# Gated cross-attention plus top-4 expert block in raw Bass: four engine streams driven by one stage schedule, hand-placed semaphores, eight fixed PSUM banks, split float32r matmuls

A Trainium2 kernel in raw Bass, reviewed for correctness before it was run.

## The reference

~~~python
import numpy as np
import jax
import jax.numpy as jnp
def _softmax(x, axis=-1):
    return jax.nn.softmax(x, axis=axis)
def _gelu(x):
    return jax.nn.gelu(x, approximate=True)
def _silu(x):
    return jax.nn.silu(x)
def _sigmoid(x):
    return jax.nn.sigmoid(x)
def _layernorm(x, axis=-1, eps=1e-05):
    m = jnp.mean(x, axis=axis, keepdims=True)
    v = jnp.var(x, axis=axis, keepdims=True)
    return (x - m) / jnp.sqrt(v + eps)
def _scatter_add(tgt, idx, src, axis=0):
    return tgt.at[idx].add(src)
def _segment_sum(src, seg, n):
    return jax.ops.segment_sum(src, seg, n)
kernel_name = 'mk_flamingo_gated_d1_seqx_r8_a73513'
def setup_inputs(seed: int=0):
    np.random.seed(seed)
    _w = jnp.asarray
    def _rec_inputs():
        import jax
        import jax.numpy as jnp
        _rk = jax.random.key(seed)
        x = -0.0005146 + 1 * jax.random.normal(jax.random.fold_in(_rk, 1), (4, 256, 128), jnp.float32)
        _lenS = 256 - jax.random.randint(jax.random.fold_in(_rk, 7), (4,), 0, max(1, 256 // 4) + 1, jnp.int32)
        _lenS2 = 256 - jax.random.randint(jax.random.fold_in(_rk, 8), (4,), 0, max(1, 256 // 4) + 1, jnp.int32)
        _ctx_768P = jax.random.normal(jax.random.fold_in(_rk, 11), (4, 16, 96), jnp.float32)
        _ctx_768c = jax.random.dirichlet(jax.random.fold_in(_rk, 511), 0.3 * jnp.ones((16,), jnp.float32), (4, 256))
        _ctx_768t = jnp.einsum('bsk,bkd->bsd', _ctx_768c, _ctx_768P)
        _ctx_768t = _ctx_768t * jax.lax.rsqrt(jnp.mean(jnp.square(_ctx_768t)) + 1e-12) * 0.953939
        ctx_768 = -0.00040386 + 0.999972 * (_ctx_768t + 0.3 * jax.random.normal(jax.random.fold_in(_rk, 611), (4, 256, 96), jnp.float32))
        _validS = jnp.arange(256)[None, :] < _lenS[:, None]
        _validS2 = jnp.arange(256)[None, :] < _lenS2[:, None]
        _causal = jnp.tril(jnp.ones((256, 256), dtype=bool))
        mask_BxS2_bk0 = jnp.logical_not(jnp.broadcast_to(_validS2[:, :], (4, 256)))
        _g = jax.random.normal(jax.random.fold_in(_rk, 9001), (2, 1), jnp.float32)
        _g = jnp.sign(_g) * jnp.maximum(jnp.abs(_g), 1.0) + (_g == 0) * 1.0
        g_xattn = _g[0]
        g_ffn = _g[1]
        return (x, ctx_768, mask_BxS2_bk0, g_xattn, g_ffn)
    x, ctx_768, mask_BxS2_bk0, g_xattn, g_ffn = _rec_inputs()
    def _L0_xattn_setup():
        import jax, jax.numpy as jnp
        import numpy as np
        DIM_IN, DIM_LAT, DIM_HEAD = (96, 128, 64)
        INNER = max(DIM_LAT, DIM_IN)
        HEADS = INNER // DIM_HEAD
        SCALE = DIM_HEAD ** (-0.5)
        RMS_EPS = 1e-08
        LN_EPS = 1e-05
        def layernorm(x, g, b):
            mu = jnp.mean(x, axis=-1, keepdims=True)
            var = jnp.mean((x - mu) ** 2, axis=-1, keepdims=True)
            return (x - mu) * jax.lax.rsqrt(var + LN_EPS) * g + b
        def rmsnorm(x, gamma):
            norm = jnp.sqrt(jnp.sum(x * x, axis=-1, keepdims=True)) * x.shape[-1] ** (-0.5)
            return x / jnp.maximum(norm, RMS_EPS) * gamma
        key = jax.random.key(seed)
        ks = jax.random.split(key, 12)
        b, n, m = (4, 512, 64)
        x = jax.random.normal(ks[0], (b, n, DIM_IN), jnp.float32)
        latents = jax.random.normal(ks[1], (b, m, DIM_LAT), jnp.float32)
        mask = jax.random.randint(ks[2], (b, n), 0, 2).astype(bool)
        s = lambda k, sh, fan: jax.random.normal(k, sh, jnp.float32) * fan ** (-0.5)
        return {'x': x, 'latents': latents, 'mask': mask, 'ln_x_g': jnp.ones((DIM_IN,), jnp.float32), 'ln_x_b': jnp.zeros((DIM_IN,), jnp.float32), 'ln_l_g': jnp.ones((DIM_LAT,), jnp.float32), 'ln_l_b': jnp.zeros((DIM_LAT,), jnp.float32), 'qn_g': jnp.ones((DIM_HEAD,), jnp.float32), 'kn_g': jnp.ones((DIM_HEAD,), jnp.float32), 'Wq': s(ks[3], (INNER, DIM_LAT), DIM_LAT), 'Wkv': s(ks[4], (2 * INNER, DIM_IN), DIM_IN), 'Wlkv': s(ks[5], (2 * INNER, DIM_LAT), DIM_LAT), 'Wo': s(ks[6], (DIM_LAT, INNER), INNER), 'bo': jnp.zeros((DIM_LAT,), jnp.float32)}
    _L0_xattn_all = _L0_xattn_setup()
    _L0_xattn_in = {k: v for k, v in _L0_xattn_all.items() if k in ('ln_x_g', 'ln_x_b', 'ln_l_g', 'ln_l_b', 'qn_g', 'kn_g', 'Wq', 'Wkv', 'Wlkv', 'Wo', 'bo')}
    del _L0_xattn_all
    def _L0_ffn_setup():
        import jax, jax.numpy as jnp
        import numpy as np
        DMODEL = 128
        N_EXPERTS = 32
        EXPERT_SIZE = 64
        N_HEADS = 4
        WEIGHT_SCALE = 1.0
        key = jax.random.key(seed)
        k0, k1, k2, k3 = jax.random.split(key, 4)
        x = jax.random.normal(k0, (2, 256, DMODEL), dtype=jnp.float32)
        expert_sel = jax.random.normal(k1, (N_EXPERTS, DMODEL), dtype=jnp.float32) * DMODEL ** (-0.5)
        keys = jax.random.normal(k2, (N_EXPERTS, DMODEL, EXPERT_SIZE), dtype=jnp.float32) * DMODEL ** (-0.5)
        values = jax.random.normal(k3, (N_EXPERTS, EXPERT_SIZE, DMODEL), dtype=jnp.float32) * (N_EXPERTS * EXPERT_SIZE) ** (-0.5)
        return {'x': x, 'expert_sel': expert_sel, 'keys': keys, 'values': values}
    _L0_ffn_all = _L0_ffn_setup()
    _L0_ffn_in = {k: v for k, v in _L0_ffn_all.items() if k in ('expert_sel', 'keys', 'values')}
    del _L0_ffn_all
    return {'x': x, 'ctx_768': ctx_768, 'mask_BxS2_bk0': mask_BxS2_bk0, 'g_xattn': g_xattn, 'g_ffn': g_ffn, 'L0_xattn_ln_x_g': _L0_xattn_in['ln_x_g'], 'L0_xattn_ln_x_b': _L0_xattn_in['ln_x_b'], 'L0_xattn_ln_l_g': _L0_xattn_in['ln_l_g'], 'L0_xattn_ln_l_b': _L0_xattn_in['ln_l_b'], 'L0_xattn_qn_g': _L0_xattn_in['qn_g'], 'L0_xattn_kn_g': _L0_xattn_in['kn_g'], 'L0_xattn_Wq': _L0_xattn_in['Wq'], 'L0_xattn_Wkv': _L0_xattn_in['Wkv'], 'L0_xattn_Wlkv': _L0_xattn_in['Wlkv'], 'L0_xattn_Wo': _L0_xattn_in['Wo'], 'L0_xattn_bo': _L0_xattn_in['bo'], 'L0_ffn_expert_sel': _L0_ffn_in['expert_sel'], 'L0_ffn_keys': _L0_ffn_in['keys'], 'L0_ffn_values': _L0_ffn_in['values']}
def reference(x, ctx_768, mask_BxS2_bk0, g_xattn, g_ffn, L0_xattn_ln_x_g, L0_xattn_ln_x_b, L0_xattn_ln_l_g, L0_xattn_ln_l_b, L0_xattn_qn_g, L0_xattn_kn_g, L0_xattn_Wq, L0_xattn_Wkv, L0_xattn_Wlkv, L0_xattn_Wo, L0_xattn_bo, L0_ffn_expert_sel, L0_ffn_keys, L0_ffn_values):
    import jax
    import jax.numpy as jnp
    def _L0_xattn_ref(x, latents, mask, ln_x_g, ln_x_b, ln_l_g, ln_l_b, qn_g, kn_g, Wq, Wkv, Wlkv, Wo, bo):
        import jax, jax.numpy as jnp
        import numpy as np
        DIM_IN, DIM_LAT, DIM_HEAD = (96, 128, 64)
        INNER = max(DIM_LAT, DIM_IN)
        HEADS = INNER // DIM_HEAD
        SCALE = DIM_HEAD ** (-0.5)
        RMS_EPS = 1e-08
        LN_EPS = 1e-05
        def layernorm(x, g, b):
            mu = jnp.mean(x, axis=-1, keepdims=True)
            var = jnp.mean((x - mu) ** 2, axis=-1, keepdims=True)
            return (x - mu) * jax.lax.rsqrt(var + LN_EPS) * g + b
        def rmsnorm(x, gamma):
            norm = jnp.sqrt(jnp.sum(x * x, axis=-1, keepdims=True)) * x.shape[-1] ** (-0.5)
            return x / jnp.maximum(norm, RMS_EPS) * gamma
        b, n, _ = x.shape
        m = latents.shape[1]
        xn = layernorm(x, ln_x_g, ln_x_b)
        ln = layernorm(latents, ln_l_g, ln_l_b)
        q = ln @ Wq.T
        kv = jnp.concatenate([xn @ Wkv.T, ln @ Wlkv.T], axis=1)
        k, v = (kv[..., :INNER], kv[..., INNER:])
        split_heads = lambda t: t.reshape(t.shape[0], t.shape[1], HEADS, DIM_HEAD).transpose(0, 2, 1, 3)
        q, k, v = (split_heads(q), split_heads(k), split_heads(v))
        qn = rmsnorm(q, qn_g) * SCALE
        kn = rmsnorm(k, kn_g)
        attn = jnp.einsum('bhid,bhjd->bhij', qn, kn)
        full_mask = jnp.pad(mask, ((0, 0), (0, m)), constant_values=True)
        attn = jnp.where(full_mask[:, None, None, :], attn, -jnp.finfo(attn.dtype).max)
        attn = jax.nn.softmax(attn, axis=-1)
        out = jnp.einsum('bhij,bhjd->bhid', attn, v)
        out = out.transpose(0, 2, 1, 3).reshape(b, m, INNER)
        return out @ Wo.T + bo
    def _L0_ffn_ref(x, expert_sel, keys, values):
        import jax, jax.numpy as jnp
        import numpy as np
        DMODEL = 128
        N_EXPERTS = 32
        EXPERT_SIZE = 64
        N_HEADS = 4
        WEIGHT_SCALE = 1.0
        B, S, D = x.shape
        xt = x.reshape(-1, D)
        N = xt.shape[0]
        sel_logits = jnp.einsum('nd,ed->ne', xt, expert_sel)
        gates = jax.nn.sigmoid(sel_logits)
        sel_val, sel_idx = jax.lax.top_k(gates, N_HEADS)
        gate_full = jnp.zeros_like(gates).at[jnp.arange(N)[:, None], sel_idx].set(sel_val)
        scores = jax.nn.relu(jnp.einsum('nd,edf->nef', xt, keys))
        scores = scores * gate_full[:, :, None]
        out = jnp.einsum('nef,efv->nv', scores, values)
        return out.reshape(B, S, -1)
    x = x + jnp.tanh(g_xattn[0]) * _L0_xattn_ref(ctx_768, _layernorm(x, axis=-1), mask_BxS2_bk0, L0_xattn_ln_x_g, L0_xattn_ln_x_b, L0_xattn_ln_l_g, L0_xattn_ln_l_b, L0_xattn_qn_g, L0_xattn_kn_g, L0_xattn_Wq, L0_xattn_Wkv, L0_xattn_Wlkv, L0_xattn_Wo, L0_xattn_bo)
    x = x + jnp.tanh(g_ffn[0]) * _L0_ffn_ref(_layernorm(x, axis=-1), L0_ffn_expert_sel, L0_ffn_keys, L0_ffn_values)
    return x
_drawn_inputs = setup_inputs
def setup_inputs(seed=0):
    import zlib
    import numpy as np
    out = dict(_drawn_inputs(seed))
    spreads = {'L0_xattn_ln_x_g': (1.0, 0.6),
     'L0_xattn_ln_x_b': (0.0, 0.382),
     'L0_xattn_ln_l_g': (1.0, 0.2),
     'L0_xattn_ln_l_b': (0.0, 0.1),
     'L0_xattn_qn_g': (1.0, 0.2),
     'L0_xattn_kn_g': (1.0, 0.2),
     'L0_xattn_bo': (0.0, 0.1)}
    factors = {}
    for name, (base, spread) in spreads.items():
        noise = np.random.default_rng([zlib.crc32(name.encode()), seed]).standard_normal(out[name].shape)
        drawn = base * np.exp(spread * noise) if base else spread * noise
        out[name] = jnp.asarray(drawn.astype(out[name].dtype))
    for name, factor in factors.items():
        out[name] = (out[name] * factor).astype(out[name].dtype)
    return out
~~~

## The kernel

A first version; none has passed the check yet.

The kernel computes the whole block on one core: both layer norms, cross-attention with normalised queries and keys, and the gated top-4 expert layer. The four batches run in two halves, so that the experts of the first half interleave with the attention of the second. Precision-critical products use hi/lo float32r pairs. The softmax shift and mask enter PSUM through a small bf16 matmul, and gates reach the expert layout as three bf16 parts through an expansion matrix. Every engine but sync walks the same `SCHEDULE`, with one semaphore per kind of event.

~~~python
from contextlib import ExitStack
import numpy as np
import concourse.bass as bass
from concourse import mybir
P = 128
ALU = mybir.AluOpType
ACT = mybir.ActivationFunctionType
F32 = mybir.dt.float32
F32R = mybir.dt.float32r
BF16 = mybir.dt.bfloat16
U8 = mybir.dt.uint8
B, S, D, DC = 4, 256, 128, 96
HEADS, DH = 2, 64
E, F = 32, 64
TOP = 4
SH = 97
EC = E * F // P
NT = B * S // P
BT = S // P
KT = 2 * BT
HALF = 2
HB = B // HALF
HT = NT // HALF
HN = HT * P
G = 6
GR = G - HEADS
NR = KT * HEADS + BT * HEADS
LN_EPS = 1e-5
RMS_EPS = 1e-8
BIG = 2.0 ** 100
SATURATED = 16.6355323
SENTINEL = -3.0e38
TAKEN = -1.0e38
WOA = D + 1
A_LAT, A_CTX = 0, G * DH
A_VEC = A_CTX + 4 * DH
V_LG, V_LB, V_CG, V_CB, V_QG, V_KG, V_GX, V_GF = range(8)
A_COLS = A_VEC + 8
B_WO, B_SEL = 0, HEADS * WOA
B_COLS = B_SEL + E
def schedule():
    def attention(h):
        yield ("norm_in", h)
        yield ("turn_in", h)
        yield ("project", h)
        yield ("norm_qk", h)
        yield ("turn_qk", h)
        yield ("row_max", h)
        yield ("turn_max", h)
        pairs = [(b, a) for b in range(HB * h, HB * h + HB) for a in range(HEADS)]
        for n, (b, a) in enumerate(pairs):
            yield ("weights", (b, a))
            if n:
                yield ("attend", pairs[n - 1])
            if n >= HEADS and n % HEADS == 0:
                yield ("out_proj", b - 1)
        yield ("attend", pairs[-1])
        yield ("out_proj", pairs[-1][0])
        yield ("norm_mid", h)
        yield ("turn_mid", h)
        yield ("select", h)
        yield ("turn_gates", h)
    def experts(h):
        for c in range(EC):
            yield ("up", (h, c))
            if c:
                yield ("down", (h, c - 1))
        yield ("down", (h, EC - 1))
        yield ("finish", h)
    first, second = list(attention(0)), list(attention(1))
    fill = list(experts(0))
    order = first
    while second or fill:
        order += fill[:1] + second[:1]
        fill, second = fill[1:], second[1:]
    return order + list(experts(1))
def gated_block(nc, x_in, ctx_in, wa_in, wb_in, mask_in, keys_in, values_in, out):
    SCHEDULE = schedule()
    with ExitStack() as ctx:
        def sb(name, shape, dt=F32):
            return ctx.enter_context(nc.sbuf_tensor(name, shape, dt))
        def sem(name):
            return ctx.enter_context(nc.semaphore(name))
        x = sb("x", [P, NT, D])
        cx = sb("cx", [P, NT, DC])
        wa = sb("wa", [P, A_COLS])
        wb = sb("wb", [P, B_COLS])
        mask_u8 = sb("mask_u8", [P, B, S], U8)
        keys = sb("keys", [P, EC * P])
        values = sb("values", [P, EC * P])
        ident = sb("ident", [P, P])
        ident_b = sb("ident_b", [P, P], BF16)
        expand = sb("expand", [3 * E, EC * P], BF16)
        shift_l = sb("shift_l", [SH, B, KT * P], BF16)
        shift_r = sb("shift_r", [SH, B, S], BF16)
        mask_b = sb("mask_b", [P, B, KT * P], BF16)
        k_hi, k_lo = sb("k_hi", [P, EC * P], F32R), sb("k_lo", [P, EC * P], F32R)
        v_hi, v_lo = sb("v_hi", [P, EC * P], F32R), sb("v_lo", [P, EC * P], F32R)
        sel_hi, sel_lo = sb("sel_hi", [P, E], F32R), sb("sel_lo", [P, E], F32R)
        tanh_g = sb("tanh_g", [P, 2])
        bn_in = sb("bn_in", [P, HALF, 2 * HT, 6])
        mv_in = sb("mv_in", [P, HALF, 2 * HT, 2])
        var_in = sb("var_in", [P, HALF, 2 * HT])
        ln_in = sb("ln_in", [P, HALF, 2 * HT])
        rs_in = sb("rs_in", [P, HALF, 4, 2 * HT])
        xn = sb("xn", [P, NT, D])
        cn = sb("cn", [P, NT, DC])
        xnT = sb("xnT", [P, B, S])
        cnT = sb("cnT", [DC, B, S])
        proj = sb("proj", [P, B, KT, G, DH + 1])
        sq = sb("sq", [P, B, NR, DH])
        ss = sb("ss", [P, B, NR])
        ms = sb("ms", [P, B, NR])
        ln_qk = sb("ln_qk", [P, HALF, HB * NR])
        rs_qk = sb("rs_qk", [P, HALF, 4, HB * NR])
        qk = sq
        kT_hi, kT_lo = sb("kT_hi", [P, B, KT * P], F32R), sb("kT_lo", [P, B, KT * P], F32R)
        qT_hi, qT_lo = sb("qT_hi", [P, B, S], F32R), sb("qT_lo", [P, B, S], F32R)
        gq = sb("gq", [P, 1])
        junk = sb("junk", [P, 2, KT * P], BF16)
        mx = sb("mx", [P, B, BT, HEADS])
        shift_c = sb("shift_c", [P, B, BT, SH], BF16)
        prob = sb("prob", [P, 2, KT, S])
        oT = sb("oT", [DH + 1, 2, HEADS, S])
        rsum = sb("rsum", [P, NT, HEADS])
        rsum_g = sb("rsum_g", [P, NT, HEADS])
        x_mid0 = sb("x_mid0", [P, NT, D])
        x_mid = sb("x_mid", [P, NT, D])
        bn_mid = sb("bn_mid", [P, HALF, HT, 6])
        mv_mid = sb("mv_mid", [P, HALF, HT, 2])
        var_mid = sb("var_mid", [P, HALF, HT])
        ln_mid = sb("ln_mid", [P, HALF, HT])
        rs_mid = sb("rs_mid", [P, HALF, 4, HT])
        xm = xn
        xm_hi, xm_lo = sb("xm_hi", [P, HALF, HN], F32R), sb("xm_lo", [P, HALF, HN], F32R)
        logit = sb("logit", [P, NT, E + 8])
        top = sb("top", [P, NT, 8])
        want = sb("want", [P, NT, 8])
        left = sb("left", [P, NT, E + 8])
        exp_l = sb("exp_l", [P, NT, E])
        one_e = sb("one_e", [P, NT, E])
        sig = sb("sig", [P, NT, E])
        gate = sb("gate", [P, NT, E])
        gate_r = sb("gate_r", [P, 2, NT, E])
        gate_p = sb("gate_p", [P, NT, 3, E], BF16)
        gateT = sb("gateT", [3 * E, HALF, HN], BF16)
        relu = keys[:, 0:2 * HN].rearrange("p (i n) -> p i n", i=2)
        hid = keys[:, 2 * HN:4 * HN].rearrange("p (i n) -> p i n", i=2)
        hid_hi, hid_lo = sb("hid_hi", [P, 2, HN], F32R), sb("hid_lo", [P, 2, HN], F32R)
        yT = xn[:, :, :].rearrange("p (h t) d -> p h (t d)", h=HALF)
        res = x_mid0
        bank = [ctx.enter_context(nc.psum_tensor(f"bank{i}", [P, 512], F32)) for i in range(8)]
        H_BANK, G_BANK, ACC_BANK = (0, 1), 2, (3, 7)
        in_x = [sem(f"in_x{h}") for h in range(HALF)]
        in_cx = [sem(f"in_cx{h}") for h in range(HALF)]
        in_wa, in_wb, in_mask = sem("in_wa"), sem("in_wb"), sem("in_mask")
        in_keys, in_values = sem("in_keys"), sem("in_values")
        out_done = sem("out_done")
        ident_zero, ident_ready, ident_b_ready = sem("ident_zero"), sem("ident_ready"), sem("ident_b_ready")
        ones_ready, zeros_ready, shift_ready, expand_ready = sem("ones_ready"), sem("zeros_ready"), sem("shift_ready"), sem("expand_ready")
        sentinels_ready = sem("sentinels_ready")
        split_w = sem("split_w")
        squares_ready = sem("squares_ready")
        hid_hi_ready = sem("hid_hi_ready")
        dve_step = sem("dve_step")
        gq_ready, mask_ready, sel_ready = sem("gq_ready"), sem("mask_ready"), sem("sel_ready")
        var_ready, xn_ready = sem("var_ready"), sem("xn_ready")
        ms_ready, qk_ready = sem("ms_ready"), sem("qk_ready")
        qk_lo_ready = sem("qk_lo_ready")
        max_taken, mx_ready, shift_set = sem("max_taken"), sem("mx_ready"), sem("shift_set")
        mid_ready, var_mid_ready, xm_ready, xm_lo_ready = sem("mid_ready"), sem("var_mid_ready"), sem("xm_ready"), sem("xm_lo_ready")
        logit_ready, gates_ready = sem("logit_ready"), sem("gates_ready")
        hid_ready, hid_lo_ready = sem("hid_ready"), sem("hid_lo_ready")
        res_ready = sem("res_ready")
        tanh_ready, act_step = sem("tanh_ready"), sem("act_step")
        y0_in, y0_qk, y0_mid = sem("y0_in"), sem("y0_qk"), sem("y0_mid")
        inT_ready, proj_ready, qk_hi_ready = sem("inT_ready"), sem("proj_ready"), sem("qk_hi_ready")
        prob_ready, oT_ready = sem("prob_ready"), sem("oT_ready")
        xm_hi_ready, exp_ready, gateT_ready = sem("xm_hi_ready"), sem("exp_ready"), sem("gateT_ready")
        relu_ready, yT_ready = sem("relu_ready"), sem("yT_ready")
        inT_done, proj_done, qkT_done = sem("inT_done"), sem("proj_done"), sem("qkT_done")
        max_done, mxT_done, score_done = sem("max_done"), sem("mxT_done"), sem("score_done")
        attend_done, out_done_pe, xmT_done = sem("attend_done"), sem("out_done_pe"), sem("xmT_done")
        logit_done, gateT_done = sem("logit_done"), sem("gateT_done")
        up_done, spread_done, down_done, resT_done = sem("up_done"), sem("spread_done"), sem("down_done"), sem("resT_done")
        def vec(v):
            return wa[:, A_VEC + v:A_VEC + v + 1]
        block = ctx.enter_context(nc.Block())
        @block.sync
        def _(sp):
            for h in range(HALF):
                t = slice(HT * h, HT * h + HT)
                sp.dma_start(x[:, t, :], x_in[:, t, :]).then_inc(in_x[h], 16)
                sp.dma_start(cx[:, t, :], ctx_in[:, t, :]).then_inc(in_cx[h], 16)
                if h == 0:
                    sp.dma_start(wa[:, :], wa_in).then_inc(in_wa, 16)
                    sp.dma_start(mask_u8[:, :, :].rearrange("p b s -> p (b s)"),
                                 mask_in.to_broadcast([P, B * S])).then_inc(in_mask, 16)
            sp.dma_start(wb[:, :], wb_in).then_inc(in_wb, 16)
            sp.dma_start(keys[:, :], keys_in).then_inc(in_keys, 16)
            sp.dma_start(values[:, :], values_in).then_inc(in_values, 16)
            for h in range(HALF):
                t = slice(HT * h, HT * h + HT)
                sp.wait_ge(res_ready, h + 1)
                sp.dma_start(out[:, t, :], res[:, t, :]).then_inc(out_done, 16)
            sp.wait_ge(out_done, 16 * HALF)
        @block.gpsimd
        def _(pool):
            pool.memset(ident[:, :], 0.0).then_inc(ident_zero, 1)
            pool.wait_ge(ident_zero, 1)
            pool.affine_select(out=ident[:, :], in_=ident[:, :], compare_op=ALU.not_equal, fill=1.0, base=0,
                               pattern=[[-1, P]], channel_multiplier=1).then_inc(ident_ready, 1)
            for b in range(B):
                pool.memset(proj[:, b, :, G - HEADS:G, DH:DH + 1], 1.0).then_inc(ones_ready, 1)
            pool.memset(shift_l[:, :, :], 0.0).then_inc(zeros_ready, 1)
            pool.memset(mask_b[:, :, S:], 0.0).then_inc(zeros_ready, 1)
            pool.memset(shift_c[:, :, :, :], 0.0).then_inc(zeros_ready, 1)
            pool.wait_ge(zeros_ready, 3)
            pool.memset(shift_c[:, :, :, 32:SH:64], 1.0).then_inc(shift_ready, 1)
            pool.memset(ident_b[:, :], 0.0).then_inc(ident_zero, 1)
            pool.wait_ge(ident_zero, 2)
            pool.affine_select(out=ident_b[:, :], in_=ident_b[:, :], compare_op=ALU.not_equal, fill=1.0, base=0,
                               pattern=[[-1, P]], channel_multiplier=1).then_inc(ident_b_ready, 1)
            pool.memset(logit[:, :, E:], SENTINEL).then_inc(sentinels_ready, 1)
            pool.memset(want[:, :, TOP:], SENTINEL).then_inc(sentinels_ready, 1)
            def squares(h):
                for b in range(HB * h, HB * h + HB):
                    pool.wait_ge(proj_ready, 3 * (b + 1))
                    kk = proj[:, b, :, 2:4, 0:DH]
                    qq = proj[:, b, BT:, 0:2, 0:DH]
                    pool.tensor_tensor(sq[:, b, 0:KT * HEADS, :].rearrange("p (t a) d -> p t a d", t=KT), kk, kk,
                                       ALU.mult).then_inc(squares_ready, 1)
                    pool.tensor_tensor(sq[:, b, KT * HEADS:, :].rearrange("p (t a) d -> p t a d", t=BT), qq, qq,
                                       ALU.mult).then_inc(squares_ready, 1)
            def hidden_hi(h, c):
                n = EC * h + c
                pool.wait_ge(hid_ready, n + 1)
                if n >= 2:
                    pool.wait_ge(down_done, n - 1)
                pool.tensor_scalar(hid_hi[:, n % 2, :], hid[:, n % 2, :], 1.0, None, ALU.mult).then_inc(hid_hi_ready, 1)
            def background():
                pool.memset(expand[:, :], 0.0).then_inc(expand_ready, 1)
                for i in range(3):
                    pool.wait_ge(expand_ready, i + 1)
                    pool.affine_select(out=expand[:, :], in_=expand[:, :], compare_op=ALU.not_equal, fill=1.0,
                                       base=-E * i, pattern=[[-1, E], [0, F]], channel_multiplier=1).then_inc(expand_ready, 1)
                for src, hi, lo, arrived in ((keys, k_hi, k_lo, in_keys), (values, v_hi, v_lo, in_values)):
                    pool.wait_ge(arrived, 16)
                    pool.tensor_scalar(hi[:, :], src[:, :], 1.0, None, ALU.mult).then_inc(split_w, 1)
                    pool.wait_ge(split_w, 1 if hi is k_hi else 3)
                    pool.tensor_tensor(lo[:, :], src[:, :], hi[:, :].bitcast(F32), ALU.subtract).then_inc(split_w, 1)
            for stage, at in SCHEDULE:
                if stage == "norm_qk":
                    squares(at)
                    if at == 0:
                        background()
                if stage == "up":
                    hidden_hi(*at)
        @block.vector
        def _(dve):
            steps = [0]
            def then(ins):
                steps[0] += 1
                ins.then_inc(dve_step, 1)
                dve.wait_ge(dve_step, steps[0])
            def newton(y, v, w):
                then(dve.scalar_tensor_tensor(w[:, 1, :], y, -0.5, y, ALU.mult, ALU.mult))
                then(dve.tensor_tensor(w[:, 2, :], w[:, 1, :], v, ALU.mult))
                then(dve.scalar_tensor_tensor(w[:, 3, :], w[:, 2, :], 1.5, y, ALU.add, ALU.mult))
            def norm_in(h):
                dve.wait_ge(in_x[h], 16)
                for j in range(HT):
                    dve.bn_stats(bn_in[:, h, j, :], x[:, HT * h + j, :])
                dve.wait_ge(in_cx[h], 16)
                for j in range(HT):
                    last = dve.bn_stats(bn_in[:, h, HT + j, :], cx[:, HT * h + j, :])
                then(last)
                for j in range(2 * HT):
                    last = dve.bn_aggr(mv_in[:, h, j, :], bn_in[:, h, j, :])
                then(last)
                dve.tensor_scalar(var_in[:, h, 0:HT], mv_in[:, h, 0:HT, 1], 1.0 + LN_EPS, LN_EPS * LN_EPS,
                                  ALU.mult, ALU.add)
                dve.tensor_scalar(var_in[:, h, HT:], mv_in[:, h, HT:, 1], LN_EPS, None, ALU.add).then_inc(var_ready, 1)
                dve.wait_ge(var_ready, h + 1)
                dve.wait_ge(y0_in, h + 1)
                newton(rs_in[:, h, 0, :], var_in[:, h, :], rs_in[:, h, :, :])
                for j in range(HT):
                    last = dve.tensor_scalar(xn[:, HT * h + j, :], x[:, HT * h + j, :], mv_in[:, h, j, 0:1],
                                             rs_in[:, h, 3, j:j + 1], ALU.subtract, ALU.mult)
                    last = dve.tensor_scalar(cn[:, HT * h + j, :], cx[:, HT * h + j, :], mv_in[:, h, HT + j, 0:1],
                                             rs_in[:, h, 3, HT + j:HT + j + 1], ALU.subtract, ALU.mult)
                    last.then_inc(xn_ready, 1)
                if h == 0:
                    dve.wait_ge(in_mask, 16)
                    dve.wait_ge(zeros_ready, 3)
                    dve.tensor_scalar(mask_b[:, :, 0:S], mask_u8[:, :, :], BIG, -BIG, ALU.mult, ALU.add).then_inc(mask_ready, 1)
                    for a in range(HEADS):
                        one, row = DH * a, DH * a + 32
                        dve.memset(shift_l[one:one + 1, :, :], 1.0).then_inc(mask_ready, 1)
                        dve.tensor_scalar(shift_l[row:row + 1, :, 0:S], mask_u8[row:row + 1, :, :], BIG, -BIG,
                                          ALU.mult, ALU.add).then_inc(mask_ready, 1)
                    dve.wait_ge(in_wa, 16)
                    dve.tensor_scalar(gq[:, :], vec(V_QG), float(DH) ** -0.5, None, ALU.mult).then_inc(gq_ready, 1)
                    dve.wait_ge(gq_ready, 1)
            def norm_qk(h):
                for b in range(HB * h, HB * h + HB):
                    dve.wait_ge(squares_ready, 2 * (b + 1))
                    last = dve.tensor_reduce(ss[:, b, :], sq[:, b, :, :], mybir.AxisListType.X, ALU.add)
                then(last)
                bb = slice(HB * h, HB * h + HB)
                dve.tensor_scalar(ms[:, bb, :], ss[:, bb, :], 1.0 / DH, RMS_EPS * RMS_EPS, ALU.mult, ALU.max).then_inc(ms_ready, 1)
                dve.wait_ge(ms_ready, h + 1)
                dve.wait_ge(y0_qk, h + 1)
                newton(rs_qk[:, h, 0, :], ms[:, bb, :].rearrange("p b r -> p (b r)"), rs_qk[:, h, :, :])
                for b in range(HB * h, HB * h + HB):
                    r0 = NR * (b - HB * h)
                    for lo, hi, src, n in ((0, KT * HEADS, proj[:, b, :, 2:4, 0:DH], KT),
                                           (KT * HEADS, NR, proj[:, b, BT:, 0:2, 0:DH], BT)):
                        r = rs_qk[:, h, 3, r0 + lo:r0 + hi].rearrange("p (t a) -> p t a", t=n).unsqueeze(3)
                        dve.tensor_tensor(qk[:, b, lo:hi, :].rearrange("p (t a) d -> p t a d", t=n), src,
                                          r.to_broadcast([P, n, HEADS, DH]), ALU.mult).then_inc(qk_ready, 1)
            def turn_qk(h):
                for b in range(HB * h, HB * h + HB):
                    dve.wait_ge(qk_hi_ready, 2 * b + 1)
                    dve.scalar_tensor_tensor(kT_lo[:, b, :], bank[4 * h + 2 * (b % HB)][:, :], vec(V_KG),
                                             kT_hi[:, b, :].bitcast(F32), ALU.mult, ALU.subtract).then_inc(qk_lo_ready, 1)
                    dve.wait_ge(qk_hi_ready, 2 * b + 2)
                    dve.scalar_tensor_tensor(qT_lo[:, b, :], bank[4 * h + 2 * (b % HB) + 1][:, 0:S], gq[:, :],
                                             qT_hi[:, b, :].bitcast(F32), ALU.mult, ALU.subtract).then_inc(qk_lo_ready, 1)
            def row_max(h):
                for b in range(HB * h, HB * h + HB):
                    for i in range(BT * HEADS):
                        n = BT * HEADS * b + i
                        dve.wait_ge(max_done, n + 1)
                        if n >= 2:
                            dve.wait_ge(max_taken, n - 1)
                        dve.tensor_tensor_reduce(junk[:, n % 2, :], bank[4 * h + i][:, :], mask_b[:, b, :], 1.0, SENTINEL,
                                                 ALU.add, ALU.max, mx[:, b, i // HEADS, i % HEADS:i % HEADS + 1]).then_inc(max_taken, 1)
                dve.wait_ge(max_taken, BT * HEADS * HB * (h + 1))
                bb = slice(HB * h, HB * h + HB)
                if h == 0:
                    dve.wait_ge(shift_ready, 1)
                dve.tensor_scalar(shift_c[:, bb, :, 0:SH:DH], mx[:, bb, :, :], -1.0, None, ALU.mult).then_inc(mx_ready, 1)
            def turn_max(h):
                for b in range(HB * h, HB * h + HB):
                    dve.wait_ge(mxT_done, b + 1)
                    dve.tensor_copy(shift_r[:, b, :], bank[4 * h + b % HB][0:SH, :].bitcast(BF16)[:, 0:S]).then_inc(shift_set, 1)
            def out_proj(b):
                h = b // HB
                for t in range(BT):
                    j = BT * b + t
                    bk = bank[4 * h + t]
                    dve.wait_ge(out_done_pe, j + 1)
                    then(dve.reciprocal(rsum[:, j, :], bk[:, 0:2 * WOA].rearrange("p (a n) -> p a n", a=HEADS)[:, :, D]))
                    if j == 0:
                        dve.wait_ge(tanh_ready, 1)
                    then(dve.tensor_scalar(rsum_g[:, j, :], rsum[:, j, :], tanh_g[:, 0:1], None, ALU.mult))
                    then(dve.scalar_tensor_tensor(x_mid0[:, j, :], bk[:, 0:D], rsum_g[:, j, 0:1], x[:, j, :],
                                                  ALU.mult, ALU.add))
                    dve.scalar_tensor_tensor(x_mid[:, j, :], bk[:, WOA:WOA + D], rsum_g[:, j, 1:2], x_mid0[:, j, :],
                                             ALU.mult, ALU.add).then_inc(mid_ready, 1)
            def norm_mid(h):
                dve.wait_ge(mid_ready, HT * (h + 1))
                for j in range(HT):
                    last = dve.bn_stats(bn_mid[:, h, j, :], x_mid[:, HT * h + j, :])
                then(last)
                for j in range(HT):
                    last = dve.bn_aggr(mv_mid[:, h, j, :], bn_mid[:, h, j, :])
                then(last)
                dve.tensor_scalar(var_mid[:, h, :], mv_mid[:, h, :, 1], LN_EPS, None, ALU.add).then_inc(var_mid_ready, 1)
                dve.wait_ge(var_mid_ready, h + 1)
                dve.wait_ge(y0_mid, h + 1)
                newton(rs_mid[:, h, 0, :], var_mid[:, h, :], rs_mid[:, h, :, :])
                for j in range(HT):
                    dve.tensor_scalar(xm[:, HT * h + j, :], x_mid[:, HT * h + j, :], mv_mid[:, h, j, 0:1],
                                      rs_mid[:, h, 3, j:j + 1], ALU.subtract, ALU.mult).then_inc(xm_ready, 1)
                if h == 0:
                    dve.wait_ge(in_wb, 16)
                    dve.tensor_copy(sel_hi[:, :], wb[:, B_SEL:B_SEL + E]).then_inc(sel_ready, 1)
                    dve.wait_ge(sel_ready, 1)
                    dve.tensor_tensor(sel_lo[:, :], wb[:, B_SEL:B_SEL + E], sel_hi[:, :].bitcast(F32),
                                      ALU.subtract).then_inc(sel_ready, 1)
            def turn_mid(h):
                dve.wait_ge(xm_hi_ready, h + 1)
                dve.tensor_tensor(xm_lo[:, h, :], bank[4 * h + 2][:, :], xm_hi[:, h, :].bitcast(F32),
                                  ALU.subtract).then_inc(xm_lo_ready, 1)
            def select(h):
                t = slice(HT * h, HT * h + HT)
                tiles = range(HT * h, HT * h + HT)
                if h == 0:
                    dve.wait_ge(sentinels_ready, 2)
                dve.wait_ge(logit_done, h + 1)
                dve.tensor_scalar(logit[:, t, 0:E], bank[4 * h + 3][:, 0:HT * E].rearrange("p (t e) -> p t e", t=HT),
                                  SATURATED, None, ALU.min).then_inc(logit_ready, 1)
                dve.wait_ge(logit_ready, h + 1)
                for j in tiles:
                    last = dve.max(top[:, j, :], logit[:, j, 0:E])
                then(last)
                then(dve.tensor_copy(want[:, t, 0:TOP], top[:, t, 0:TOP]))
                for j in tiles:
                    last = dve.match_replace(left[:, j, :], want[:, j, :], logit[:, j, :], SENTINEL)
                dve.wait_ge(exp_ready, h + 1)
                then(dve.tensor_scalar(one_e[:, t, :], exp_l[:, t, :], 1.0, None, ALU.add))
                then(dve.reciprocal(sig[:, t, :], one_e[:, t, :]))
                then(dve.scalar_tensor_tensor(gate[:, t, :], left[:, t, 0:E], TAKEN, sig[:, t, :], ALU.is_lt, ALU.mult))
                then(dve.tensor_copy(gate_p[:, t, 0, :], gate[:, t, :]))
                then(dve.tensor_tensor(gate_r[:, 0, t, :], gate[:, t, :], gate_p[:, t, 0, :], ALU.subtract))
                then(dve.tensor_copy(gate_p[:, t, 1, :], gate_r[:, 0, t, :]))
                dve.tensor_tensor(gate_p[:, t, 2, :], gate_r[:, 0, t, :], gate_p[:, t, 1, :], ALU.subtract).then_inc(gates_ready, 1)
            def up(h, c):
                n = EC * h + c
                dve.wait_ge(relu_ready, n + 1)
                dve.wait_ge(spread_done, n + 1)
                if n >= 2:
                    dve.wait_ge(hid_hi_ready, n - 1)
                    dve.wait_ge(hid_lo_ready, n - 1)
                dve.tensor_tensor(hid[:, n % 2, :], bank[G_BANK][:, :], relu[:, n % 2, :], ALU.mult).then_inc(hid_ready, 1)
                dve.wait_ge(hid_hi_ready, n + 1)
                if n >= 2:
                    dve.wait_ge(down_done, n - 1)
                dve.tensor_tensor(hid_lo[:, n % 2, :], hid[:, n % 2, :], hid_hi[:, n % 2, :].bitcast(F32),
                                  ALU.subtract).then_inc(hid_lo_ready, 1)
            def finish(h):
                t = slice(HT * h, HT * h + HT)
                dve.wait_ge(resT_done, h + 1)
                dve.scalar_tensor_tensor(res[:, t, :].rearrange("p t d -> p (t d)"), bank[ACC_BANK[h]][:, :],
                                         tanh_g[:, 1:2], x_mid[:, t, :].rearrange("p t d -> p (t d)"),
                                         ALU.mult, ALU.add).then_inc(res_ready, 1)
            run = {"norm_in": norm_in, "norm_qk": norm_qk, "turn_qk": turn_qk, "row_max": row_max, "turn_max": turn_max,
                   "out_proj": out_proj, "norm_mid": norm_mid, "turn_mid": turn_mid, "select": select,
                   "up": lambda at: up(*at), "finish": finish}
            for stage, at in SCHEDULE:
                if stage in run:
                    run[stage](at)
        @block.scalar
        def _(act):
            steps = [0]
            def start_rsqrt(y0, ln, v, ready):
                steps[0] += 1
                act.activation(ln, v, ACT.Ln).then_inc(act_step, 1)
                act.wait_ge(act_step, steps[0])
                act.activation(y0, ln, ACT.Exp, scale=-0.5).then_inc(ready, 1)
            def norm_in(h):
                if h == 0:
                    act.wait_ge(in_wa, 16)
                    act.activation(tanh_g[:, :], wa[:, A_VEC + V_GX:A_VEC + V_GF + 1], ACT.Tanh).then_inc(tanh_ready, 1)
                    act.preload_act_table_set("natural_log_exp_and_others")
                act.wait_ge(var_ready, h + 1)
                start_rsqrt(rs_in[:, h, 0, :], ln_in[:, h, :], var_in[:, h, :], y0_in)
            def turn_in(h):
                for b in range(HB * h, HB * h + HB):
                    bk = bank[4 * h + b % HB]
                    act.wait_ge(inT_done, b + 1)
                    act.activation(xnT[:, b, :], bk[:, 0:S], ACT.Identity, bias=vec(V_LB), scale=vec(V_LG)).then_inc(inT_ready, 1)
                    act.activation(cnT[:, b, :], bk[0:DC, S:2 * S], ACT.Identity, bias=vec(V_CB)[0:DC], scale=vec(V_CG)[0:DC]).then_inc(inT_ready, 1)
            def project(h):
                for b in range(HB * h, HB * h + HB):
                    for i in range(3):
                        n = 3 * b + i
                        bk = bank[4 * h + (n - 3 * HB * h + 2) % 4]
                        act.wait_ge(proj_done, n + 1)
                        if i < BT:
                            src = bk[:, 0:G * DH].rearrange("p (g d) -> p g d", g=G)
                            act.activation(proj[:, b, BT + i, :, 0:DH], src, ACT.Copy).then_inc(proj_ready, 1)
                        else:
                            src = bk[:, :].rearrange("p (t g d) -> p t g d", t=BT, g=4)
                            act.activation(proj[:, b, 0:BT, 2:G, 0:DH], src, ACT.Copy).then_inc(proj_ready, 1)
            def norm_qk(h):
                act.wait_ge(ms_ready, h + 1)
                bb = slice(HB * h, HB * h + HB)
                start_rsqrt(rs_qk[:, h, 0, :], ln_qk[:, h, :], ms[:, bb, :].rearrange("p b r -> p (b r)"), y0_qk)
            def turn_qk(h):
                if h == 0:
                    act.wait_ge(gq_ready, 1)
                for b in range(HB * h, HB * h + HB):
                    act.wait_ge(qkT_done, 2 * b + 1)
                    act.activation(kT_hi[:, b, :], bank[4 * h + 2 * (b % HB)][:, :], ACT.Copy, scale=vec(V_KG)).then_inc(qk_hi_ready, 1)
                    act.wait_ge(qkT_done, 2 * b + 2)
                    act.activation(qT_hi[:, b, :], bank[4 * h + 2 * (b % HB) + 1][:, 0:S], ACT.Copy, scale=gq[:, :]).then_inc(qk_hi_ready, 1)
            def weights(b, a):
                h, n = b // HB, HEADS * b + a
                for i in range(2):
                    act.wait_ge(score_done, 2 * n + i + 1)
                    if n >= 2 and i == 0:
                        act.wait_ge(attend_done, n - 1)
                    act.activation(prob[:, n % 2, 2 * i:2 * i + 2, :], bank[4 * h + 2 + i][:, :].rearrange("p (t s) -> p t s", t=2),
                                   ACT.Exp).then_inc(prob_ready, 1)
            def attend(b, a):
                h, n = b // HB, HEADS * b + a
                act.wait_ge(attend_done, n + 1)
                if b >= 2:
                    act.wait_ge(out_done_pe, BT * (b - 1))
                act.activation(oT[:, b % 2, a, :], bank[4 * h + a][0:DH + 1, 0:S], ACT.Copy).then_inc(oT_ready, 1)
            def norm_mid(h):
                act.wait_ge(var_mid_ready, h + 1)
                start_rsqrt(rs_mid[:, h, 0, :], ln_mid[:, h, :], var_mid[:, h, :], y0_mid)
            def turn_mid(h):
                act.wait_ge(xmT_done, h + 1)
                act.activation(xm_hi[:, h, :], bank[4 * h + 2][:, :], ACT.Copy).then_inc(xm_hi_ready, 1)
            def select(h):
                t = slice(HT * h, HT * h + HT)
                act.wait_ge(logit_ready, h + 1)
                act.activation(exp_l[:, t, :], logit[:, t, 0:E], ACT.Exp, scale=-1.0).then_inc(exp_ready, 1)
            def turn_gates(h):
                act.wait_ge(gateT_done, h + 1)
                act.activation(gateT[:, h, :], bank[4 * h][0:3 * E, :].bitcast(BF16)[:, 0:HN], ACT.Copy).then_inc(gateT_ready, 1)
            def up(h, c):
                n = EC * h + c
                act.wait_ge(up_done, n + 1)
                if n >= 2:
                    act.wait_ge(hid_ready, n - 1)
                act.activation(relu[:, n % 2, :], bank[H_BANK[n % 2]][:, :], ACT.Relu).then_inc(relu_ready, 1)
            def finish(h):
                act.wait_ge(down_done, EC * (h + 1))
                act.activation(yT[:, h, :], bank[ACC_BANK[h]][:, :], ACT.Copy).then_inc(yT_ready, 1)
            run = {"norm_in": norm_in, "turn_in": turn_in, "project": project, "norm_qk": norm_qk, "turn_qk": turn_qk,
                   "weights": lambda at: weights(*at), "attend": lambda at: attend(*at), "norm_mid": norm_mid,
                   "turn_mid": turn_mid, "select": select, "turn_gates": turn_gates,
                   "up": lambda at: up(*at), "finish": finish}
            for stage, at in SCHEDULE:
                if stage in run:
                    run[stage](at)
        @block.tensor
        def _(pe):
            def product(o, lhs, rhs, start, stop):
                (lh, ll), (rh, rl) = lhs, rhs
                pe.matmul(o, ll, rh, start=start, stop=False)
                pe.matmul(o, lh, rl, start=False, stop=False)
                return pe.matmul(o, lh, rh, start=False, stop=stop)
            def turn_in(h):
                if h == 0:
                    pe.wait_ge(ident_ready, 1)
                for b in range(HB * h, HB * h + HB):
                    bk = bank[4 * h + b % HB]
                    pe.wait_ge(xn_ready, BT * (b + 1))
                    for t in range(BT):
                        pe.transpose(bk[:, P * t:P * t + P], xn[:, BT * b + t, :], ident[:, :])
                    for t in range(BT):
                        last = pe.transpose(bk[0:DC, S + P * t:S + P * t + P], cn[:, BT * b + t, :], ident[:, :])
                    last.then_inc(inT_done, 1)
            def project(h):
                if h == 0:
                    pe.wait_ge(in_wa, 16)
                for b in range(HB * h, HB * h + HB):
                    for i in range(3):
                        n = 3 * b + i
                        k = n - 3 * HB * h
                        bk = bank[4 * h + (k + 2) % 4]
                        pe.wait_ge(inT_ready, 2 * (b + 1))
                        if k == 3:
                            pe.wait_ge(inT_ready, 2 * (HB * h + 2))
                        if k >= 4:
                            pe.wait_ge(proj_ready, n - 3)
                        if i < BT:
                            last = pe.matmul(bk[:, 0:G * DH], xnT[:, b, P * i:P * i + P], wa[:, A_LAT:A_LAT + G * DH],
                                             start=True, stop=True)
                        else:
                            for t in range(BT):
                                last = pe.matmul(bk[:, 4 * DH * t:4 * DH * (t + 1)], cnT[:, b, P * t:P * t + P],
                                                 wa[0:DC, A_CTX:A_CTX + 4 * DH], start=True, stop=True)
                        last.then_inc(proj_done, 1)
            def turn_qk(h):
                pe.wait_ge(proj_ready, 3 * HB * (h + 1))
                for b in range(HB * h, HB * h + HB):
                    pe.wait_ge(qk_ready, 2 * (b + 1))
                    for kind, tiles, first in ((0, KT, 0), (1, BT, KT)):
                        bk = bank[4 * h + 2 * (b % HB) + kind]
                        for t in range(tiles):
                            src = qk[:, b, HEADS * (first + t):HEADS * (first + t + 1), :].rearrange("p a d -> p (a d)")
                            last = pe.transpose(bk[:, P * t:P * t + P], src, ident[:, :])
                        last.then_inc(qkT_done, 1)
            def row_max(h):
                pe.wait_ge(qk_lo_ready, 2 * HB * (h + 1))
                pe.wait_ge(qk_hi_ready, 2 * HB * (h + 1))
                for b in range(HB * h, HB * h + HB):
                    for i in range(BT * HEADS):
                        n, t, a = BT * HEADS * b + i, i // HEADS, i % HEADS
                        if b % HB:
                            pe.wait_ge(max_taken, n - BT * HEADS + 1)
                        rows = slice(DH * a, DH * a + DH)
                        pe.matmul(bank[4 * h + i][:, :], qT_hi[rows, b, P * t:P * t + P], kT_hi[rows, b, :],
                                  start=True, stop=True).then_inc(max_done, 1)
            def turn_max(h):
                if h == 0:
                    pe.wait_ge(ident_b_ready, 1)
                pe.wait_ge(mx_ready, h + 1)
                for b in range(HB * h, HB * h + HB):
                    bk = bank[4 * h + b % HB][0:SH, :].bitcast(BF16)
                    for t in range(BT):
                        last = pe.transpose(bk[:, P * t:P * t + P], shift_c[:, b, t, :], ident_b[:, :])
                    last.then_inc(mxT_done, 1)
            def weights(b, a):
                h, n = b // HB, HEADS * b + a
                if n == 0:
                    pe.wait_ge(mask_ready, 1 + 2 * HEADS)
                if (b % HB, a) == (0, 0):
                    pe.wait_ge(shift_set, HB * (h + 1))
                rows = slice(DH * a, DH * a + DH)
                for i in range(2):
                    bk = bank[4 * h + 2 + i]
                    if (b % HB, a) != (0, 0):
                        pe.wait_ge(prob_ready, 2 * (n - 1) + i + 1)
                    for t in range(2 * i, 2 * i + 2):
                        o = bk[:, S * (t % 2):S * (t % 2) + S]
                        keys_t = slice(P * t, P * t + P)
                        pe.matmul(o, shift_l[DH * a:DH * a + 33, b, keys_t], shift_r[DH * a:DH * a + 33, b, :], start=True, stop=False)
                        last = product(o, (kT_hi[rows, b, keys_t], kT_lo[rows, b, keys_t]),
                                       (qT_hi[rows, b, :], qT_lo[rows, b, :]), False, True)
                    last.then_inc(score_done, 1)
            def attend(b, a):
                h, n = b // HB, HEADS * b + a
                if n == 0:
                    pe.wait_ge(ones_ready, B)
                if b % HB:
                    pe.wait_ge(mid_ready, BT * b)
                pe.wait_ge(prob_ready, 2 * n + 2)
                for t in range(KT):
                    last = pe.matmul(bank[4 * h + a][0:DH + 1, 0:S], proj[:, b, t, 4 + a, :], prob[:, n % 2, t, :],
                                     start=(t == 0), stop=(t == KT - 1))
                last.then_inc(attend_done, 1)
            def out_proj(b):
                h = b // HB
                if b == 0:
                    pe.wait_ge(in_wb, 16)
                pe.wait_ge(oT_ready, HEADS * (b + 1))
                for t in range(BT):
                    for a in range(HEADS):
                        last = pe.matmul(bank[4 * h + t][:, WOA * a:WOA * a + WOA], oT[:, b % 2, a, P * t:P * t + P],
                                         wb[0:DH + 1, B_WO + WOA * a:B_WO + WOA * a + WOA], start=True, stop=True)
                    last.then_inc(out_done_pe, 1)
            def turn_mid(h):
                pe.wait_ge(prob_ready, 2 * HEADS * HB * (h + 1))
                for j in range(HT * h, HT * h + HT):
                    pe.wait_ge(xm_ready, j + 1)
                    t = j - HT * h
                    last = pe.transpose(bank[4 * h + 2][:, P * t:P * t + P], xm[:, j, :], ident[:, :])
                last.then_inc(xmT_done, 1)
            def select(h):
                if h == 0:
                    pe.wait_ge(sel_ready, 2)
                pe.wait_ge(xm_hi_ready, h + 1)
                pe.wait_ge(xm_lo_ready, h + 1)
                for t in range(HT):
                    tt = slice(P * t, P * t + P)
                    last = product(bank[4 * h + 3][:, E * t:E * t + E], (xm_hi[:, h, tt], xm_lo[:, h, tt]),
                                   (sel_hi[:, :], sel_lo[:, :]), True, True)
                last.then_inc(logit_done, 1)
            def turn_gates(h):
                pe.wait_ge(gates_ready, h + 1)
                bk = bank[4 * h][0:3 * E, :].bitcast(BF16)
                for t in range(HT):
                    src = gate_p[:, HT * h + t, :, :].rearrange("p i e -> p (i e)")
                    last = pe.transpose(bk[:, P * t:P * t + P], src, ident_b[:, :])
                last.then_inc(gateT_done, 1)
            def up(h, c):
                n = EC * h + c
                cc = slice(P * c, P * c + P)
                if n == 0:
                    pe.wait_ge(split_w, 2)
                    pe.wait_ge(expand_ready, 4)
                if c == 0:
                    pe.wait_ge(gateT_ready, h + 1)
                if n >= 2:
                    pe.wait_ge(relu_ready, n - 1)
                product(bank[H_BANK[n % 2]][:, :], (k_hi[:, cc], k_lo[:, cc]), (xm_hi[:, h, :], xm_lo[:, h, :]),
                        True, True).then_inc(up_done, 1)
                if n >= 1:
                    pe.wait_ge(hid_ready, n)
                pe.matmul(bank[G_BANK][:, :], expand[:, cc], gateT[:, h, :], start=True, stop=True).then_inc(spread_done, 1)
            def down(h, c):
                n = EC * h + c
                cc = slice(P * c, P * c + P)
                if n == 0:
                    pe.wait_ge(split_w, 4)
                pe.wait_ge(hid_hi_ready, n + 1)
                pe.wait_ge(hid_lo_ready, n + 1)
                last = product(bank[ACC_BANK[h]][:, :], (v_hi[:, cc], v_lo[:, cc]),
                               (hid_hi[:, n % 2, :], hid_lo[:, n % 2, :]), c == 0, c == EC - 1)
                last.then_inc(down_done, 1)
            def finish(h):
                pe.wait_ge(yT_ready, h + 1)
                for t in range(HT):
                    last = pe.transpose(bank[ACC_BANK[h]][:, P * t:P * t + P], yT[:, h, P * t:P * t + P], ident[:, :])
                last.then_inc(resT_done, 1)
            run = {"turn_in": turn_in, "project": project, "turn_qk": turn_qk, "row_max": row_max, "turn_max": turn_max,
                   "weights": lambda at: weights(*at), "attend": lambda at: attend(*at), "out_proj": out_proj,
                   "turn_mid": turn_mid, "select": select, "turn_gates": turn_gates,
                   "up": lambda at: up(*at), "down": lambda at: down(*at), "finish": finish}
            for stage, at in SCHEDULE:
                if stage in run:
                    run[stage](at)
def kernel(**inputs):
    import concourse.bacc as bacc
    from concourse.bass_utils import run_bass_kernel_spmd
    a = {k: np.asarray(v) for k, v in inputs.items()}
    f32 = np.float32
    def tiles(t):
        return np.ascontiguousarray(t.reshape(NT, P, t.shape[-1]).transpose(1, 0, 2))
    wa = np.zeros((P, A_COLS), f32)
    wa[:, 0:P] = a["L0_xattn_Wq"].T
    wa[:, P:A_CTX] = a["L0_xattn_Wlkv"].T
    wa[0:DC, A_CTX:A_VEC] = a["L0_xattn_Wkv"].T
    wa[:, A_VEC + V_LG] = a["L0_xattn_ln_l_g"]
    wa[:, A_VEC + V_LB] = a["L0_xattn_ln_l_b"]
    wa[0:DC, A_VEC + V_CG] = a["L0_xattn_ln_x_g"]
    wa[0:DC, A_VEC + V_CB] = a["L0_xattn_ln_x_b"]
    for h in range(HEADS):
        wa[DH * h:DH * h + DH, A_VEC + V_QG] = a["L0_xattn_qn_g"]
        wa[DH * h:DH * h + DH, A_VEC + V_KG] = a["L0_xattn_kn_g"]
    wa[:, A_VEC + V_GX] = a["g_xattn"]
    wa[:, A_VEC + V_GF] = a["g_ffn"]
    wb = np.zeros((P, B_COLS), f32)
    for h in range(HEADS):
        wb[0:DH, WOA * h:WOA * h + D] = a["L0_xattn_Wo"][:, DH * h:DH * h + DH].T
        wb[DH, WOA * h + D] = 1.0
    wb[:, B_SEL:B_SEL + E] = a["L0_ffn_expert_sel"].T
    wb[DH, 0:D] = a["L0_xattn_bo"]
    arrays = {
        "x_in": tiles(a["x"]),
        "ctx_in": tiles(a["ctx_768"]),
        "wa_in": wa,
        "wb_in": wb,
        "mask_in": np.ascontiguousarray(a["mask_BxS2_bk0"]).reshape(1, B * S),
        "keys_in": np.ascontiguousarray(a["L0_ffn_keys"].transpose(1, 0, 2).reshape(D, E * F)),
        "values_in": np.ascontiguousarray(a["L0_ffn_values"].reshape(EC, P, D).transpose(1, 0, 2).reshape(P, EC * D)),
    }
    nc = bacc.Bacc("TRN2", target_bir_lowering=False, num_devices=1)
    args = [nc.dram_tensor(n, v.shape, mybir.dt.from_np(v.dtype), kind="ExternalInput").ap() for n, v in arrays.items()]
    out = nc.dram_tensor("out", (P, NT, D), F32, kind="ExternalOutput").ap()
    gated_block(nc, *args, out)
    got = run_bass_kernel_spmd(nc, [arrays], core_ids=[0]).results[0]["out"]
    return np.ascontiguousarray(got.transpose(1, 0, 2)).reshape(B, S, D)
~~~

## The check

The check is the build for the chip, then a run in the instruction-level simulator with its race detector on. The run must end, and the outputs must be finite and agree with the reference within bounds. The ways it can end:

A. it passes
B. a data race: two accesses to the same memory (SBUF, PSUM or DRAM) that nothing orders, a PSUM bank conflict among them
C. a semaphore race: a wait that different increments can meet, or an increment or clear that is not ordered with a wait and can change what the wait sees
D. deadlock or hang: instructions wait on each other for ever, whether the build finds the cycle, the simulator stops, or the run times out
E. NaN or inf turns up in an output or on the way
F. wrong values: finite, but they differ from the reference by more than the check allows
G. a read of memory that was never written or still holds another tile's data, or an access out of bounds
H. the build refuses the kernel: no space, an operand or instruction that the hardware rules do not allow, or a check of the builder such as low-precision accumulation
I. the chip stops the program with an error

## The review, before the run

**Deadlock.** All engines but sync iterate the same list. Every wait points to the same stage or an earlier one.
- `up(n)` needs `down_done >= n-1`, meaning down n-2, which is scheduled before it.
- `attend(1,0)` needs `mid_ready >= 2`, from `out_proj(0)` one pair earlier.
- The Pool's `norm_qk(1)` needs `proj_ready` 9 and then 12, both from `project(1)`, which is earlier.

**PSUM banks.**
- `project` maps k=0..5 to banks 2,3,0,1,2,3. Bank 0 is freed by `inT_ready`, bank 1 by the `k == 3` wait, and reuse by `proj_ready >= n-3`. These hold for n=4 and n=10.
- In `turn_qk` DVE reads a bank only after `qk_hi_ready`, so ACT and DVE never share one at once. `turn_mid` does the same through `xm_hi_ready`.
- `row_max` reuses a bank at `max_taken >= n-3`. `weights` reuses one at `prob_ready >= 2(n-1)+i+1`.
- `attend` and `out_proj` share banks 4h and 4h+1, ordered by `oT_ready` and `mid_ready`.
- Experts of half 0 hold banks 0–3 while attention of half 1 holds 4–7. Bank 7 becomes an accumulator only after `gates_ready` 2.

**Accumulation flags.** The Trainium skill's PSUM page says a starting matmul clears the written bits of its whole bank. Groups sharing a bank in `weights` and `select` run one after another. The long `down` group owns its bank, so no open sum is lost.

**Buffers used again.**
- `relu` and `hid` overlay `keys`. PE waits `split_w >= 2` before the first `up`, and ACT and DVE follow from `up_done`, so the Pool's reads of `keys` are over.
- `hid_hi` and `hid_lo` wait for `down_done >= n-1`. `hid` waits for `hid_hi_ready` and `hid_lo_ready >= n-1`.
- `qk = sq` is written after the waited reduce. `xm` and `yT` over `xn` follow the PE transposes that read them. `oT` waits `out_done_pe`, and `prob` waits `attend_done`.

**Semaphores.** Each has one producing engine, or a DMA semaphore per half. `out_done` is read only at its full 32. `mask_ready` reaches 5, `expand_ready` 4 and `split_w` 4, as awaited.

**Same-engine hazards.** DVE chains go through `then(...)`. Unsignalled ops before `last` rely on in-order completion. The hi/lo steps wait on their own producer.

**Layouts and numerics.**
- Context keys occupy tiles 0–1 and latents 2–3, matching the concat.
- The doubled layer norm reduces to `v*(1+eps)+eps²`, as coded.
- Row 64 of `wb` carries `bo` and the 1.0, so the bias survives the division by the row sum.
- Shift rows 0/64 and mask rows 32/96 match in `shift_l` and `shift_r`.
- Masked scores near -2^100 give exp 0, and latent keys are never masked.
- `match_replace` gets four real values. Its four sentinels match only the padding columns.

**Uninitialised reads.** The query groups of context tiles in `proj` are never written and never read. `shift_l` and `shift_c` are zeroed first. Every PSUM read covers written columns only.

**Space.** The tensors sum to about 209,800 bytes per partition. The skill's SBUF page leaves about 208 KiB (212,992 bytes), so it fits with roughly 3 KB spare.

**Least trust.** Builder acceptance is the weakest point:
- The flat `expand[:, :]` is given a two-dimensional `pattern=[[-1, E], [0, F]]`.
- The mask is a bool DRAM tensor copied by a non-casting queue into a `U8` tile.
- The bf16 `junk` is the output of `tensor_tensor_reduce`.
- float32r operands start at partition 64.

A second, weaker doubt is the Pool's `ones` column in `proj`. It is interleaved with unordered ACT writes, but the bytes are disjoint. None of these shows a concrete violation.

A 0.63, B 0.08, C 0.03, D 0.02, E 0.02, F 0.06, G 0.02, H 0.13, I 0.01

Forecast: A

## The result

The version passed the check.

## Why

The pass means the build accepted the kernel, the run ended, and the race detector and the output comparison raised nothing. No run with a part left out is shown, so the reasons below come from reading the code. The failures named for slips are not run.

**PSUM banks.** Two readers of one bank are kept in sequence. In `turn_qk` the Vector engine reads a key bank only after `dve.wait_ge(qk_hi_ready, 2 * b + 1)`, which follows the Scalar engine's read of the same bank. The tensor engine starts `row_max` only after `qk_lo_ready` and `qk_hi_ready` both reach `2 * HB * (h + 1)`. Without the first wait, both engines could read one bank at once.

In `project`, k runs 0 to 5 over banks 2, 3, 0, 1, 2, 3 of the half. Bank 1 still holds the second batch's transposes when k is 3, which is why `if k == 3` waits for `inT_ready` at `2 * (HB * h + 2)`. The ordinary wait, `2 * (b + 1)`, gives the same number here, because k = 3 already belongs to the second batch. The extra line is therefore redundant. The wait `proj_ready, n - 3` does the work for k = 4 and 5: at n = 4 it asks for 1, the copy out of k = 0.

**Interleaved halves.** Experts of half 0 use banks 0 to 3 while attention of half 1 uses 4 to 7. The last attention-side use of bank 7 is half 1's logits. It becomes the accumulator after `pe.wait_ge(gates_ready, h + 1)`, which comes after the Vector engine's read.

**Accumulation.** The Trainium skill's PSUM page says a starting matmul clears the written bits of its whole bank in the quadrants it writes. In `weights`, two column ranges share a bank, but each group ends before the next starts. The `down` sum stays open over 16 chunks and owns its bank. Placing `G_BANK` there would have lost partial sums.

**Overlaid memory.** `relu` and `hid` lie inside `keys`. The tensor engine waits for `split_w` 2 before the first `up`. The Scalar engine then waits for `up_done`, and the Vector engine for `relu_ready`, so the Pool has finished reading `keys`. Slots reuse on `hid_ready`, `hid_hi_ready`, `hid_lo_ready` and `down_done` at `n - 1`, which means chunk n-2 is finished. A bound of `n - 2` would by itself promise only chunk n-3, though other waits in the chain also order some of these reuses: `up_done` for chunk n already implies `hid_ready` at `n - 1`, because the tensor engine waits for that in the chunk before.

**Same-engine order.** Most Vector chains pass through `then(...)`, which signals and waits; others wait on a named semaphore such as `var_ready`. Where only `last` signals, the code relies on in-order completion for the earlier instructions, and the race detector raised nothing there.

**Numbers.** `row_max` multiplies only the hi parts, and `shift_c` rounds the maximum to bf16. Both are harmless, because the same rounded shift is applied to every key of a row and cancels in the division by the row sum. Unmasked exponents stay near or below zero. `exp(-0.5 * ln v)` is only a starting value, and `newton` refines it once. The factor `1.0 + LN_EPS` with `LN_EPS * LN_EPS` is the exact collapse of the two layer norms. The four `SENTINEL` entries of `want` match only the padding columns of `logit`.

**Space.** The tensors add up to 209,796 bytes per partition, against about 212,992 by the skill's SBUF page.

The evidence does not settle how close the output came to the bound. It also does not show which of the hi/lo products the bound requires, or whether every wait is needed.

## On a chip

A simulator pass leaves open whether the chip rounds float32r operands, and the Pool and Scalar writes of the hi parts, as the simulator does; nothing shown describes this. It also leaves open the top-4 choice for tokens with nearly equal logits, since the code picks by exact comparison of computed logits. The ScalarE page gives error budgets for `exp`, but that the single Newton step is enough on the chip is not run.

## The review in hindsight

The forecast was right. The deciding step was the bank ledger with counts: "`row_max` reuses a bank at `max_taken >= n-3`", together with the `project` mapping and the chain from `split_w` through `up_done` that protects the memory under `relu` and `hid`. The byte total of about 209,800 closed the space question, which was tight.

The four builder doubts were kept apart from demonstrated faults. Reading could not close them, and the pass shows the build took all four.

Three places were thin. "Every wait points to the same stage or an earlier one" was supported by three examples, not a list per engine. The `k == 3` wait was credited with freeing bank 1, although `2 * (b + 1)` already equals it there. The numerics list did not discuss the hi-only maximum, its rounding to bf16, or the Newton step. Those held, but the review stated no reason why.

## What to carry to other kernels

When one schedule drives several engines, keep a ledger for each PSUM bank and each overlaid buffer: last reader, next writer, and the exact semaphore count between them. With two slots, a wait of `n - 1` on a one-per-trip semaphore means trip n-2 is finished; check that number at the first reuse and at the change of half. By the skill's PSUM page, also check that no starting matmul shares a bank and quadrant with a sum that is still open.
